# A change to a kernel

A Trainium2 kernel in raw Bass. Each change is traced through the code before it is run; then its result is given, and at the end why.

## The inputs

From the reference program:

~~~python
kernel_name = 'mk_adj_preln_d4_adj_r2_86c03c'
~~~

The reference program's inputs, by name, type and shape:

~~~text
x: float32 [4096, 64]
adj: float32 [4096, 4096]
L0_gnn_t: float32 [1]
L1_gnn_weight: float32 [64, 64]
L2_gnn_W: float32 [64, 64]
L2_gnn_b: float32 [64]
L3_gnn_W_gat: float32 [64, 64]
L3_gnn_a_gat: float32 [128, 1]
L3_gnn_w_ih_e: float32 [192, 128]
L3_gnn_w_hh_e: float32 [192, 64]
L3_gnn_b_ih_e: float32 [192]
L3_gnn_b_hh_e: float32 [192]
L3_gnn_w_ih_n: float32 [192, 64]
L3_gnn_w_hh_n: float32 [192, 64]
L3_gnn_b_ih_n: float32 [192]
L3_gnn_b_hh_n: float32 [192]
~~~

## The kernel

This version passes the check below. Parts that the changes do not touch are left out, as marked.

~~~python
from contextlib import ExitStack
import numpy as np
import concourse.bass as bass
from concourse import mybir
F32 = mybir.dt.float32
F32R = mybir.dt.float32r
BF16 = mybir.dt.bfloat16
ALU = mybir.AluOpType
ACT = mybir.ActivationFunctionType
AX_X = mybir.AxisListType.X
P = 128
EPS = 1e-5
F_CONST, B_CONST, R_CONST = 1.0, 0.1, 0.01
ALPHA = 0.2
NEG_INF = -9000000000000000.0
ABSENT = -3.0e38
def gnn_stack(nc, x, adj, bd1, w2s, b2, wgat_t2, a2, wih_n_t, b_in, we1, we2, haug, out):
    N, D = x.shape
    RT = N // P
    IT = 4
    BLK = IT * P
    NB = N // BLK
    NQ = 4
    QC = N // NQ
    NT = N // P
    NS = NT // 2
    SQ = NS // NQ
    G3 = 3 * D
    EV = G3 + 2
    GT = 4
    NG = NT // GT
    NSLOT = 4
    turned_dram = nc.dram_tensor("turned_adj", (NB, NG, P, GT * BLK), F32, kind="Internal").ap()
    turned_chunks = turned_dram.rearrange("b (q g) p n -> b q p g n", q=NQ)
    adj_blocks = adj.rearrange("(b t p) j -> b p t j", t=IT, p=P)
    x_rows = x.rearrange("(t p) d -> p t d", p=P)
    out_rows = out.rearrange("(b t p) d -> b p t d", t=IT, p=P)
    with ExitStack() as ctx:
        def sb(name, shape, dt=F32):
            return ctx.enter_context(nc.sbuf_tensor(name, shape, dt))
        def sem(name):
            return ctx.enter_context(nc.semaphore(name))
        PS = ctx.enter_context(nc.psum_tensor("PS", [P, 8, 512], F32))
        TURN, ACC_A, ACC_P, ACC_M, ACC_N, TAIL, TAIL2 = 0, 2, 3, 4, 5, 6, 7
        G4 = PS[:, 4:8, :]
        U4 = PS[:, 0:2, 0:2 * G3].rearrange("p b (h g) -> p b h g", h=2)
        G1, U1 = PS[:, 6:7, :], PS[:, 0, :]
        WIDE = 1
        nat = sb("nat", [P, NQ, IT, QC])
        chunk = nat[:].rearrange("p q t (k n) -> p q (t k) n", n=BLK)
        spill = sb("spill", [P, NSLOT * GT * BLK])
        groups = spill[:].rearrange("p (g k n) -> p g k n", g=NSLOT, k=GT)
        H3T = spill[0:D, 0:N]
# ... lines 54 to 57 left out
        X = sb("X", [P, RT, D])
        H_buf = sb("H_buf", [P, RT * 2 * D])
        H01 = H_buf[:].rearrange("p (t d) -> p t d", t=RT)
        H3 = H_buf[:, 0:RT * D].rearrange("p (t d) -> p t d", t=RT)
        RH, PN, NN, OO = (H_buf[:, RT * D + k * 2 * IT * D:RT * D + (k + 1) * 2 * IT * D]
                          .rearrange("p (k t d) -> p k t d", k=2, t=IT) for k in range(4))
        H2 = sb("H2", [P, RT, D])
        H3HL = sb("H3HL", [P, RT, 2 * D], F32R)
# ... lines 66 to 71 left out
        b2_sb = sb("b2_sb", [P, D])
# ... lines 73 to 83 left out
        LG = 8
        xc = sb("xc", [P, LG, D])
        sq = sb("sq", [P, LG, D])
        st = sb("st", [P, 5, LG])
        hrow = sb("hrow", [P, IT, D])
        wrow = sb("wrow", [P, IT, D])
# ... lines 90 to 100 left out
        V = sb("V", [P, IT, 3])
        E = sb("E", [P, IT, 3])
        sm = sb("sm", [P, 4, IT])
        row_term = sb("row_term", [P, 2, IT])
        pr = sb("pr", [P, IT, 2])
        T1 = sb("T1", [P, IT, G3])
        TH = sb("TH", [P, 2, IT, 2 * D])
# ... lines 108 to 110 left out
        nat_loaded = [sem(f"nat_loaded{i}") for i in range(NQ)]
# ... lines 112 to 115 left out
        turned = sem("turned")
        spilled = [sem(f"spilled{i}") for i in range(NSLOT)]
        step_used = sem("step_used")
        even_out = sem("even_out")
        odd_out = sem("odd_out")
        signs_done = sem("signs_done")
        above_done = sem("above_done")
# ... lines 123 to 127 left out
        var_ready = sem("var_ready")
        std_ready = sem("std_ready")
        h_ready = sem("h_ready")
        tail_ready = sem("tail_ready")
        rows_ready = sem("rows_ready")
        hT_made = sem("hT_made")
        hT_saved = sem("hT_saved")
# ... lines 135 to 150 left out
        block = ctx.enter_context(nc.Block())
        def over_blocks(eng, body, last_apart):
            body(0, True, False)
            with eng.Fori(1, NB - 1 if last_apart else NB) as b:
                body(b, False, False)
            if last_apart:
                body(NB - 1, False, True)
        def either_way(eng, pass3):
            eng.wait_ge(any_below_ready, 1)
            some = eng.value_load(any_below[0:1, 0:1], min_val=0, max_val=1)
            with eng.If(some != 0):
                pass3(True)
            with eng.Else():
                pass3(False)
        def sums_saved(b, below):
            return 2 * NB + b * (4 if below else 2)
        def group_free(eng, b, g):
            if not (isinstance(b, int) and b == 0 and g < NSLOT):
                eng.wait_ge(spilled[g % NSLOT], 16 * (b * (NG // NSLOT) + g // NSLOT))
        def all_spilled(eng):
            for k in range(NSLOT):
                eng.wait_ge(spilled[k], 16 * (NG // NSLOT) * NB)
        @block.sync
        def _(sp):
            for g in range(RT // LG):
                sp.dma_start(X[:, g * LG:(g + 1) * LG, :], x_rows[:, g * LG:(g + 1) * LG, :]).then_inc(x_loaded[g], 16)
            sp.dma_start(bd1_sb[:], bd1).then_inc(bd1_loaded, 16)
            def load_adj(b, q):
                sp.dma_start(nat[:, q, :, :], adj_blocks[b, :, :, q * QC:(q + 1) * QC]).then_inc(nat_loaded[q], 16)
            def spill_group(b, g):
                sp.wait_ge(even_out, b * NS + (g + 1) * GT // 2)
                sp.wait_ge(odd_out, b * NS + (g + 1) * GT // 2)
                sp.dma_start(turned_dram[b, g], spill[:, (g % NSLOT) * GT * BLK:(g % NSLOT + 1) * GT * BLK])\
                  .then_inc(spilled[g % NSLOT], 16)
            def load_turned(b, q):
                sp.dma_start(chunk[:, q, :, :].rearrange("p (g k) n -> p g (k n)", k=GT),
                             turned_chunks[b, q]).then_inc(nat_loaded[q], 16)
            for q in range(NQ):
                load_adj(0, q)
            with sp.Fori(1, NB) as b:
                for q in range(NQ):
                    spill_group(b - 1, 2 * q)
                    spill_group(b - 1, 2 * q + 1)
                    sp.wait_ge(turned, (b - 1) * NT + (q + 1) * 2 * SQ + 4)
                    load_adj(b, q)
            for g in range(NG):
                spill_group(NB - 1, g)
            for k in range(NSLOT):
                sp.wait_ge(spilled[k], 16 * (NG // NSLOT) * (NB - 1))
            sp.wait_ge(turned, NB * NT)
            sp.wait_ge(signs_done, NB * NQ * IT)
            sp.wait_ge(above_done, NB * NQ * IT)
            for q in range(NQ):
                load_turned(0, q)
            all_spilled(sp)
            for p in (1, 2):
                if p == 2:
                    for q in range(NQ):
                        sp.wait_ge(step_used, (NB - 1) * NS + (q + 1) * SQ)
                        load_turned(0, q)
                with sp.Fori(1, NB) as b:
                    for q in range(NQ):
                        sp.wait_ge(step_used, ((p - 1) * NB + b - 1) * NS + (q + 1) * SQ)
                        load_turned(b, q)
        @block.gpsimd
        def _(pool):
            nc.gpsimd.memset(ident[:], 0.0)
            pool.drain()
            nc.gpsimd.affine_select(out=ident[:], in_=ident[:], compare_op=ALU.not_equal, fill=1.0, base=0,
                                    pattern=[[-1, P]], channel_multiplier=1).then_inc(ident_made, 1)
            with nc.allow_non_contiguous_dma(reason="the diagonal"):
                loads = [(w2s_sb, w2s), (wg_sb, wgat_t2), (a2_sb, a2), (wn_sb, wih_n_t),
                         (we1_sb, we1), (we2_sb, we2), (haug_sb, haug),
                         (b2_sb, b2.to_broadcast([P, D])), (b_in_sb, b_in.to_broadcast([P, D]))]
                for dst, src in loads:
                    pool.dma_start(dst[:, 0:src.shape[1]], src).then_inc(w_loaded, 16)
                diag = bass.AP(tensor=adj.tensor, offset=adj.offset, ap=[[N + 1, P], [P * (N + 1), RT], [1, 1]])
                pool.dma_start(dN[:].rearrange("p (t o) -> p t o", o=1), diag).then_inc(w_loaded, 16)
            with pool.Fori(0, NB) as b:
                pool.wait_ge(out_ready, b * IT + IT)
                pool.dma_start(out_rows[b], X[:, bass.ds(b * IT, IT), :]).then_inc(stored, 16)
            pool.wait_ge(stored, 16 * NB)
        N_LOADS = 10
        @block.tensor
        def _(pe):
            def turn(b, s):
                if s % SQ == 0:
                    pe.wait_ge(nat_loaded[(s // SQ) % NQ], 16 * (b + s // NS + 1))
                for c in (2 * s, 2 * s + 1):
                    q, k = (c // (2 * SQ)) % NQ, c % (2 * SQ)
                    for it in range(IT):
                        ins = pe.transpose(PS[:, TURN + c % 2, it * P:(it + 1) * P],
                                           nat[:, q, it, k * P:(k + 1) * P], ident[:])
                    ins.then_inc(turned, 1)
            def products(p, b, s, below):
                cs = (2 * s, 2 * s + 1)
                for c in cs:
                    A = groups[:, (c // GT) % NSLOT, c % GT, :] if p == 0 else chunk[:, c // (2 * SQ), c % (2 * SQ), :]
                    if p == 0:
                        ins = pe.matmul(PS[:, ACC_A, :], H01[:, c, :], A, start=c == 0, stop=c == NT - 1)
                    else:
                        half = slice(D * (c % 2), D * (c % 2) + D)
                        ins = pe.matmul(PS[half, ACC_A, :], (H2, H3)[p - 1][:, c, :], A, start=c < 2, stop=c >= NT - 2)
                if p == 2:
                    if s == NS - 1:
                        ins.then_inc(sums_a, 1)
                    for c in cs if below else ():
                        half = slice(D * (c % 2), D * (c % 2) + D)
                        pe.matmul(PS[half, ACC_N, :], H3[:, c, :], low[:, c % 4, :], start=c < 2, stop=c >= NT - 2)
                    if s == 0 and not (isinstance(b, int) and b == 0):
                        pe.wait_ge(acc_saved, sums_saved(b, below))
                    for c in cs:
                        ins = pe.matmul(PS[:, ACC_P, :], H3HL[:, c, :], pos[:, c % 8, :], start=c == 0, stop=c == NT - 1)
                    for c in cs if below else ():
                        ins = pe.matmul(PS[:, ACC_M, :], H3HL[:, c, :], neg[:, c % 4, :], start=c == 0, stop=c == NT - 1)
                if p > 0:
                    ins.then_inc(step_used, 1)
                elif s == NS - 1:
                    ins.then_inc(acc_full, 1)
            def tail12(p, b):
                pe.wait_ge(acc_saved, p * NB + b + 1)
                for it in range(IT):
                    rows = saved[:, 0, it * P:(it + 1) * P]
                    w, n = ((bd1_sb, 2 * D), (w2s_sb, D))[p]
                    ins = pe.matmul(PS[:, TAIL, it * n:(it + 1) * n], rows, w[:], start=True, stop=True)
                ins.then_inc(tail_ready, 1)
            def turn_h3(b):
                for it in range(IT):
                    ins = pe.transpose(PS[0:D, TAIL2, it * P:(it + 1) * P], hrow[:, it, :], ident[:])
                ins.then_inc(hT_made, 1)
            def tail3(b, it, below):
                cols = slice(it * P, (it + 1) * P)
                if it == 0:
                    pe.wait_ge(acc_saved, sums_saved(b + 1, below))
                    pe.wait_ge(hT_block, b + 1)
                elif below:
                    pe.wait_ge(pn_ready, b * IT + it)
                G = G1[:, 0, :] if below else G4[:, it, :]
                U = U1[:, 0:G3] if below else U4[:, it // 2, it % 2, :]
                pe.matmul(G, hT[:, cols], haug_sb[:], start=True, stop=False, skip_group_check=True)
                pe.matmul(G[:, D:D + EV], saved[:, 1, cols], we1_sb[:], start=False, stop=not below, skip_group_check=True)
                if below:
                    pe.matmul(G[:, D:D + EV], saved[:, 2, cols], we2_sb[:], start=False, stop=True, skip_group_check=True)
                    pe.matmul(U1[:, G3:2 * G3], saved[:, 3, cols], v2_sb[:], start=True, stop=True)
                ins = pe.matmul(U, saved[:, 0, cols], v2_sb[:], start=True, stop=True)
                if below or it == IT - 1:
                    ins.then_inc(tail_ready, 1)
            def widen_diag(b):
                pe.wait_ge(diag_made, b + 1)
                pe.matmul(PS[0:D, WIDE, :], ones[:], diag_sq[:].rearrange("p t q -> p (t q)"),
                          start=True, stop=True).then_inc(diag_wide, 1)
            def pass_block(p, below=False):
                def body(b, first, last):
                    for s in range(NS):
                        if p == 0:
                            pe.wait_ge(even_out, b * NS + s + 1)
                            pe.wait_ge(odd_out, b * NS + s + 1)
                            if not (last and s == NS - 1):
                                turn(b, s + 1)
                        elif s % SQ == 0:
                            pe.wait_ge(nat_loaded[s // SQ], 16 * (p * NB + b + 1))
                        if p == 2 and s == 0:
                            widen_diag(b)
                        if s == 0 and not first:
                            pe.wait_ge(acc_saved, p * NB + b if p < 2 else sums_saved(b - 1, below) + (2 if below else 1))
                        if first and p == 0 and (2 * s) % LG == 0:
                            pe.wait_ge(h_ready, 2 * s // LG + 1)
                        if first and p > 0 and s == 0:
                            pe.wait_ge(rows_ready, p * NB)
                        if p == 2:
                            pe.wait_ge(masked, b * NS + s + 1)
                        if not first and p == 1 and s == 8:
                            pe.wait_ge(rows_ready, NB + b)
                        products(p, b, s, below)
                        if not first and p < 2 and s == 2:
                            tail12(p, b - 1)
                        if not first and p == 1 and s == 8:
                            turn_h3(b - 1)
                        if not first and p == 2 and s in ((1, 4, 7, 10) if below else (1, 2, 3, 4)):
                            tail3(b - 1, (s - 1) // (3 if below else 1), below)
                return body
            pe.wait_ge(ident_made, 1)
            pe.wait_ge(consts_made, 1)
# ... lines 334 to 336 left out
            pe.wait_ge(w_loaded, 16 * N_LOADS)
            pe.matmul(PS[:, TAIL2, 0:2], wg_sb[:], a2_sb[:], start=True, stop=True)
            pe.matmul(PS[:, TAIL2, 2:2 + G3], wg_sb[:], wn_sb[:], start=True, stop=True).then_inc(prod_made, 1)
            tail12(0, NB - 1)
            pe.wait_ge(below_counted, 1)
            pe.matmul(PS[0:1, TAIL2, 0:1], below_p[:], ones[:, 0:1], start=True, stop=True).then_inc(below_summed, 1)
            over_blocks(pe, pass_block(1), False)
            tail12(1, NB - 1)
            pe.wait_ge(rows_ready, 2 * NB)
            turn_h3(NB - 1)
            pe.wait_ge(hT_saved, NB)
            def pass3(below):
                over_blocks(pe, pass_block(2, below), False)
                for it in range(IT):
                    tail3(NB - 1, it, below)
            either_way(pe, pass3)
        @block.scalar
        def _(act):
            def out_even(b, s):
                g, k = divmod(2 * s, GT)
                act.wait_ge(turned, b * NT + 2 * s + 1)
                if k == 0:
                    group_free(act, b, g)
                nc.scalar.copy(groups[:, g % NSLOT, k, :], PS[:, TURN, :]).then_inc(even_out, 1)
            def count_signs(b, s, first):
                q, it = s // SQ, s % SQ
                act.drain()
                if s == 0 and not first:
                    act.wait_ge(counts_taken, b)
                nc.scalar.activation(junk_a[:], nat[:, q, it, :], ACT.Sign,
                                     accum_out=sgn_blk[:, it, q:q + 1]).then_inc(signs_done, 1)
            def save(p, b):
                act.wait_ge(*((acc_full, b + 1) if p == 0 else (step_used, (b + 1) * NS)))
                nc.scalar.copy(saved[:, 0, :], PS[:, ACC_A, :]).then_inc(acc_saved, 1)
            def deviations(n_before, tiles):
                act.wait_ge(var_ready, n_before + 1)
                nc.scalar.activation(st[:, 3, 0:tiles], st[:, 2, 0:tiles], ACT.Sqrt, bias=eps_sb[:],
                                     scale=1.0 / D).then_inc(std_ready, 1)
            def save_h3t(b):
                act.wait_ge(hT_made, b + 1)
                nc.scalar.copy(H3T[:, bass.ds(b * BLK, BLK)], PS[0:D, TAIL2, :]).then_inc(hT_saved, 1)
            def fetch_hT(b):
                nc.scalar.copy(hT[0:D, :], H3T[:, bass.ds(b * BLK, BLK)]).then_inc(hT_block, 1)
            def a1(u, G, n):
                act.wait_ge(v_ready, u + 1)
                nc.scalar.activation(E[:, 0:n, :], V[:, 0:n, :], ACT.Exp)
                nc.scalar.activation(TH[:, 0, 0:n, :], G[:, :, D:3 * D], ACT.Tanh, scale=0.5).then_inc(e_ready, 1)
            def a2_(u, U, n):
                act.wait_ge(p_ready, u + 1)
                for k in range(n):
                    src = U[:, 0:G3] if n == 1 else U[:, k // 2, k % 2, :]
                    ins = nc.scalar.activation(T1[:, k, :], src, ACT.Copy, scale=pr[:, k, 0:1])
                ins.then_inc(t_ready, 1)
            def a3(u, n):
                act.wait_ge(g_ready, u + 1)
                nc.scalar.activation(TH[:, 1, 0:n, :], T1[:, 0:n, 0:2 * D], ACT.Tanh, scale=0.5).then_inc(r_ready, 1)
            def a4(u, n):
                act.wait_ge(pn_ready, u + 1)
                nc.scalar.activation(NN[:, :, 0:n, :], PN[:, :, 0:n, :], ACT.Tanh).then_inc(n_ready, 1)
# ... lines 396 to 412 left out
            def pass_block(p, below=False):
                def body(b, first, last):
                    for s in range(NS):
                        if p == 0:
                            out_even(b, s)
                        if not first and s == 0 and p < 2:
                            save(p, b - 1)
                        if p == 0 and first and s // SQ + 1 < RT // LG and s % 2 == 0:
                            deviations(2 * (s // SQ + 1) + s % SQ // 2, LG)
                        if p == 0:
                            count_signs(b, s, first)
                        if not first and p < 2 and s == 5:
                            deviations(2 * (RT // LG) + p * NB + b - 1, IT)
                        if not first and p == 1 and s == 10:
                            save_h3t(b - 1)
                        if p == 2:
                            if not first:
                                tail3_step(b - 1, s, below)
                            if s == (NS - 2 if below else 9):
                                fetch_hT(b)
                return body
            act.wait_ge(consts_made, 1)
            for n in range(2):
                deviations(n, LG)
            over_blocks(act, pass_block(0), True)
            save(0, NB - 1)
            deviations(2 * (RT // LG) + NB - 1, IT)
            all_spilled(act)
            over_blocks(act, pass_block(1), False)
            save(1, NB - 1)
# ... lines 443 to 445 left out
            def pass3(below):
                over_blocks(act, pass_block(2, below), False)
                for s in range(NS):
                    tail3_step(NB - 1, s, below)
            either_way(act, pass3)
        @block.vector
        def _(dve):
            def wide(col, n):
                return col.rearrange("p (t o) -> p t o", o=1).to_broadcast([P, n, D])
            def norm_a(src, tiles):
                dve.tensor_reduce(st[:, 0, 0:tiles], src, AX_X, ALU.add)
                dve.drain()
                dve.tensor_scalar(st[:, 1, 0:tiles], st[:, 0, 0:tiles], 1.0 / D, None, ALU.mult)
                dve.drain()
                dve.tensor_tensor(xc[:, 0:tiles, :], src, wide(st[:, 1, 0:tiles], tiles), ALU.subtract)
                dve.drain()
                dve.tensor_tensor(sq[:, 0:tiles, :], xc[:, 0:tiles, :], xc[:, 0:tiles, :], ALU.mult)
                dve.drain()
                dve.tensor_reduce(st[:, 2, 0:tiles], sq[:, 0:tiles, :], AX_X, ALU.add).then_inc(var_ready, 1)
            def norm_b(dst, tiles, n_before):
                dve.wait_ge(std_ready, n_before + 1)
                dve.reciprocal(st[:, 4, 0:tiles], st[:, 3, 0:tiles])
                dve.drain()
                return dve.scalar_tensor_tensor(dst, xc[:, 0:tiles, :], 0.0, wide(st[:, 4, 0:tiles], tiles),
                                                ALU.max, ALU.mult)
            def out_odd(b, s):
                g, k = divmod(2 * s + 1, GT)
                dve.wait_ge(turned, b * NT + 2 * s + 2)
                if k == 1:
                    group_free(dve, b, g)
                dve.tensor_copy(groups[:, g % NSLOT, k, :], PS[:, TURN + 1, :]).then_inc(odd_out, 1)
            def count_above(b, s):
                q, it = s // SQ, s % SQ
                dve.drain()
                dve.tensor_scalar(junk_v[:], nat[:, q, it, :], 0.0, None, ALU.is_gt, ALU.add,
                                  accum_out=pos_blk[:, it, q:q + 1]).then_inc(above_done, 1)
            def take_counts(b):
                dve.drain()
                dve.wait_ge(signs_done, (b + 1) * NQ * IT)
                dve.tensor_reduce(sgn_n[:, bass.ds(b * IT, IT)], sgn_blk[:], AX_X, ALU.add)
                dve.tensor_reduce(pos_n[:, bass.ds(b * IT, IT)], pos_blk[:], AX_X, ALU.add).then_inc(counts_taken, 1)
            def tail1_a(b):
                t = bass.ds(b * IT, IT)
                dve.wait_ge(tail_ready, b + 1)
                Q = PS[:, TAIL, :].rearrange("p (t n) -> p t n", t=IT)
                dve.tensor_tensor(wrow[:], Q[:, :, 0:D], H01[:, t, 0:D], ALU.mult)
                dve.tensor_tensor(X[:, t, :], X[:, t, :], Q[:, :, D:2 * D], ALU.add)
                dve.drain()
                dve.tensor_reduce(row_term[:, 0, :], wrow[:], AX_X, ALU.add)
                dve.drain()
                dve.tensor_scalar(row_term[:, 1, :], row_term[:, 0, :], -R_CONST, F_CONST, ALU.mult, ALU.add)
                dve.drain()
                dve.tensor_tensor(X[:, t, :], X[:, t, :], wide(row_term[:, 1, :], IT), ALU.add)
                dve.drain()
                norm_a(X[:, t, :], IT)
            def tail1_b(b):
                norm_b(H2[:, bass.ds(b * IT, IT), :], IT, 2 * (RT // LG) + b).then_inc(rows_ready, 1)
            def tail2_a(b):
                t = bass.ds(b * IT, IT)
                dve.wait_ge(tail_ready, NB + b + 1)
                Q = PS[:, TAIL, 0:IT * D].rearrange("p (t n) -> p t n", t=IT)
                dve.tensor_tensor(X[:, t, :], X[:, t, :], b2_sb[:].rearrange("p (o d) -> p o d", o=1).to_broadcast([P, IT, D]), ALU.add)
                dve.drain()
                dve.tensor_tensor(X[:, t, :], X[:, t, :], Q, ALU.add)
                dve.drain()
                norm_a(X[:, t, :], IT)
            def tail2_b(b):
                t = bass.ds(b * IT, IT)
                norm_b(hrow[:], IT, 2 * (RT // LG) + NB + b)
                dve.drain()
                dve.tensor_copy(H3[:, t, :], hrow[:])
                dve.tensor_copy(H3HL[:, t, 0:D], hrow[:])
                dve.drain()
                dve.tensor_tensor(H3HL[:, t, D:2 * D], hrow[:], H3HL[:, t, 0:D].bitcast(F32), ALU.subtract).then_inc(rows_ready, 1)
            def mask(b, s, below):
                b, s = b + s // NS, s % NS
                if s % SQ == 0:
                    dve.wait_ge(nat_loaded[s // SQ], 16 * (2 * NB + b + 1))
                dve.wait_ge(step_used, NB * NS + b * NS + s + 1 - (2 if below else 4))
                cs = (2 * s, 2 * s + 1)
                for c in cs:
                    A = chunk[:, c // (2 * SQ), c % (2 * SQ), :]
                    ins = dve.tensor_scalar(pos[:, c % 8, :], A, 0.0, None, ALU.is_gt)
                for c in cs if below else ():
                    A = chunk[:, c // (2 * SQ), c % (2 * SQ), :]
                    dve.tensor_scalar(neg[:, c % 4, :], A, 0.0, None, ALU.is_lt)
                    dve.tensor_scalar(low[:, c % 4, :], A, 0.0, None, ALU.min)
                if below:
                    dve.drain()
                for c in cs if below else ():
                    A = chunk[:, c // (2 * SQ), c % (2 * SQ), :]
                    ins = dve.tensor_scalar(A, A, 0.0, None, ALU.max)
                ins.then_inc(masked, 1)
            def make_diag(b):
                dve.tensor_tensor(diag_sq[:], ident[:].rearrange("p (o q) -> p o q", o=1).to_broadcast([P, IT, P]),
                                  dN[:, bass.ds(b * IT, IT)].rearrange("p (t o) -> p t o", o=1).to_broadcast([P, IT, P]),
                                  ALU.mult).then_inc(diag_made, 1)
            def own_terms(b, below):
                dve.drain()
                dve.wait_ge(diag_wide, b + 1)
                W = PS[0:D, WIDE, :]
                for k, op in ((0, ALU.max), (1, ALU.is_gt), (2, ALU.is_lt), (3, ALU.min))[:4 if below else 2]:
                    dve.scalar_tensor_tensor(own[0:D, k, :], W, 0.0, H3T[:, bass.ds(b * BLK, BLK)], op, ALU.mult)
            def save3(b, below):
                dve.drain()
                dve.wait_ge(sums_a, b + 1)
                for n, (k, bank) in enumerate(((0, ACC_A), (3, ACC_N), (1, ACC_P), (2, ACC_M)) if below
                                              else ((0, ACC_A), (1, ACC_P))):
                    if n == 1:
                        dve.wait_ge(step_used, (NB + b + 1) * NS)
                    dve.tensor_tensor(saved[:, k, :], PS[:, bank, :], own[:, k, :], ALU.subtract).then_inc(acc_saved, 1)
            def last_dim(ap, n, w):
                return ap.rearrange("p (t o) -> p t o", o=1).to_broadcast([P, n, w])
            def d1(u, t, G, n):
                dve.wait_ge(tail_ready, 2 * NB + u + 1)
                ev = G[:, :, 4 * D:4 * D + 2]
                dve.tensor_scalar(V[:, 0:n, 0:2], ev, ALPHA, None, ALU.mult)
# ... lines 563 to 569 left out
                dve.drain()
                dve.tensor_tensor(V[:, 0:n, :], V[:, 0:n, :], last_dim(sm[:, 0, 0:n], n, 3), ALU.subtract).then_inc(v_ready, 1)
            def d2(u, t, n):
                dve.wait_ge(e_ready, u + 1)
                dve.tensor_tensor(V[:, 0:n, :], E[:, 0:n, :], cnt[:, t, :], ALU.mult)
                dve.drain()
                dve.tensor_reduce(sm[:, 1, 0:n], V[:, 0:n, :], AX_X, ALU.add)
                dve.drain()
                dve.reciprocal(sm[:, 2, 0:n], sm[:, 1, 0:n])
                dve.drain()
                dve.tensor_tensor(pr[:, 0:n, :], E[:, 0:n, 0:2], last_dim(sm[:, 2, 0:n], n, 2), ALU.mult).then_inc(p_ready, 1)
            def d3(u, G, n, below):
                dve.wait_ge(t_ready, u + 1)
                if below:
                    dve.scalar_tensor_tensor(T1[:, 0, :], U1[:, G3:2 * G3], pr[:, 0, 1:2], T1[:, 0, :], ALU.mult, ALU.add)
                    dve.drain()
                dve.tensor_tensor(T1[:, 0:n, 0:2 * D], T1[:, 0:n, 0:2 * D], G[:, :, 6 * D:8 * D], ALU.add).then_inc(g_ready, 1)
                dve.tensor_tensor(T1[:, 0:n, 2 * D:G3], T1[:, 0:n, 2 * D:G3],
                                  b_in_sb[:].rearrange("p (o d) -> p o d", o=1).to_broadcast([P, n, D]), ALU.add)
            def d4(u, G, n):
                dve.wait_ge(r_ready, u + 1)
                for k, hn in ((0, G[:, :, 0:D]), (1, G[:, :, 5 * D:6 * D])):
                    dve.scalar_tensor_tensor(RH[:, k, 0:n, :], TH[:, k, 0:n, 0:D], 1.0, hn, ALU.add, ALU.mult)
                dve.drain()
                dve.scalar_tensor_tensor(PN[:, 1, 0:n, :], RH[:, 1, 0:n, :], 0.5, T1[:, 0:n, 2 * D:G3], ALU.mult, ALU.add)
                dve.scalar_tensor_tensor(PN[:, 0, 0:n, :], RH[:, 0, 0:n, :], 0.5, G[:, :, 3 * D:4 * D], ALU.mult, ALU.add)\
                    .then_inc(pn_ready, 1)
            def d5(u, t, n):
                dve.wait_ge(n_ready, u + 1)
                for k in range(2):
                    dve.tensor_tensor(OO[:, k, 0:n, :], H3[:, t, :], NN[:, k, 0:n, :], ALU.subtract)
                dve.drain()
                for k in range(2):
                    dve.scalar_tensor_tensor(OO[:, k, 0:n, :], TH[:, k, 0:n, D:2 * D], 1.0, OO[:, k, 0:n, :], ALU.add, ALU.mult)
            def d6(t, n):
                dve.drain()
                dve.tensor_tensor(OO[:, 0, 0:n, :], OO[:, 0, 0:n, :], OO[:, 1, 0:n, :], ALU.add)
                dve.tensor_tensor(NN[:, 0, 0:n, :], NN[:, 0, 0:n, :], NN[:, 1, 0:n, :], ALU.add)
                dve.drain()
                dve.scalar_tensor_tensor(RH[:, 0, 0:n, :], OO[:, 0, 0:n, :], 0.5, NN[:, 0, 0:n, :], ALU.mult, ALU.add)
                dve.drain()
                dve.tensor_tensor(RH[:, 1, 0:n, :], RH[:, 0, 0:n, :], last_dim(dN[:, t], n, D), ALU.mult)
                dve.drain()
                dve.tensor_tensor(X[:, t, :], X[:, t, :], RH[:, 1, 0:n, :], ALU.add).then_inc(out_ready, n)
            def tail3_step(b, s, below):
                if below:
# ... lines 616 to 628 left out
                if k == 2:
                    d4(u, G, n)
                if k == (2 if below else 3):
                    d5(u, t, n)
                if k == (2 if below else 4):
                    d6(t, n)
            def pass_block(p, below=False):
                def body(b, first, last):
                    for s in range(NS):
                        if p == 0:
                            out_odd(b, s)
                        if p == 0 and first and (g := s // SQ + 1) < RT // LG:
                            if s % SQ == 0:
                                first_norm(g)
                            if s % SQ == 2:
                                second_norm(g)
                        if p == 0:
                            count_above(b, s)
                            if s == NS - 1:
                                take_counts(b)
                        if p < 2 and not first and s == 3:
                            (tail1_a, tail2_a)[p](b - 1)
                        if p < 2 and not first and s == 6:
                            (tail1_b, tail2_b)[p](b - 1)
                        if p == 2:
                            if s == 0 and not first:
                                save3(b - 1, below)
                            ahead = 0 if below else 2
                            if first and s == 0:
                                for k in range(ahead):
                                    mask(b, k, below)
                            if s == 1:
                                own_terms(b, below)
                            if not (last and s + ahead >= NS):
                                mask(b, s + ahead, below)
                            if not first:
                                tail3_step(b - 1, s, below)
                            if s == 5 and not last:
                                make_diag(b + 1)
                return body
            def first_norm(g):
                t = slice(g * LG, (g + 1) * LG)
                dve.wait_ge(x_loaded[g], 16)
                norm_a(X[:, t, :], LG)
                norm_b(H01[:, t, 0:D], LG, 2 * g)
                dve.drain()
                dve.scalar_tensor_tensor(X[:, t, :], H01[:, t, 0:D], -B_CONST, X[:, t, :], ALU.mult, ALU.add)
            def second_norm(g):
                t = slice(g * LG, (g + 1) * LG)
                dve.drain()
                norm_a(X[:, t, :], LG)
                norm_b(H01[:, t, D:2 * D], LG, 2 * g + 1).then_inc(h_ready, 1)
            def take_products():
                dve.wait_ge(w_loaded, 16 * N_LOADS)
                dve.wait_ge(prod_made, 1)
                for w, k in ((we1_sb, 0), (we2_sb, 1)):
                    dve.tensor_copy(w[:, G3:G3 + 1], PS[:, TAIL2, k:k + 1])
                    dve.tensor_copy(w[:, G3 + 1:EV], PS[:, TAIL2, 1 - k:2 - k])
                dve.tensor_copy(v2_sb[:], PS[:, TAIL2, 2:2 + G3])
            def count_rows():
                dve.drain()
                dve.tensor_scalar(dsign[:, 0, :], dN[:], 0.0, None, ALU.is_gt)
                dve.tensor_scalar(dsign[:, 1, :], dN[:], 0.0, None, ALU.is_lt)
                dve.tensor_tensor(sgn_n[:], pos_n[:], sgn_n[:], ALU.subtract)
                dve.drain()
                dve.tensor_reduce(below_p[:], sgn_n[:], AX_X, ALU.add).then_inc(below_counted, 1)
                dve.tensor_tensor(cnt[:, :, 0], pos_n[:], dsign[:, 0, :], ALU.subtract)
                dve.tensor_tensor(cnt[:, :, 1], sgn_n[:], dsign[:, 1, :], ALU.subtract)
                dve.drain()
                dve.tensor_tensor(sgn_n[:], cnt[:, :, 0], cnt[:, :, 1], ALU.add)
                dve.tensor_scalar(pen[:], cnt[:, :, 0:2], 0.0, ABSENT, ALU.is_equal, ALU.mult)
                dve.drain()
                dve.tensor_scalar(cnt[:, :, 2], sgn_n[:], -1.0, float(N), ALU.mult, ALU.add)
                dve.wait_ge(below_summed, 1)
                dve.tensor_scalar(any_below[:], PS[0:1, TAIL2, 0:1], 0.0, None, ALU.not_equal).then_inc(any_below_ready, 1)
            dve.memset(eps_sb[:], EPS)
            dve.memset(ones[:], 1.0)
            dve.memset(hT[:], 1.0)
            dve.memset(V[:], NEG_INF).then_inc(consts_made, 1)
            first_norm(0)
            second_norm(0)
            over_blocks(dve, pass_block(0), True)
            tail1_a(NB - 1)
            tail1_b(NB - 1)
            take_products()
            count_rows()
            over_blocks(dve, pass_block(1), False)
            tail2_a(NB - 1)
            tail2_b(NB - 1)
            all_spilled(dve)
            dve.memset(own, 0.0)
            make_diag(0)
            dve.wait_ge(hT_saved, NB)
            def pass3(below):
                over_blocks(dve, pass_block(2, below), True)
                save3(NB - 1, below)
                for s in range(NS):
                    tail3_step(NB - 1, s, below)
            either_way(dve, pass3)
def kernel(**inputs):
    import concourse.bacc as bacc
    from concourse.bass_utils import run_bass_kernel_spmd
    a = {k: np.asarray(v) for k, v in inputs.items()}
    D = a["x"].shape[1]
# ... lines 733 to 759 left out
    for name, v in arrays.items():
        v = np.ascontiguousarray(v)
        maps[f"in_{name}"] = v
        args.append(nc.dram_tensor(f"in_{name}", v.shape, mybir.dt.from_np(v.dtype), kind="ExternalInput").ap())
    out = nc.dram_tensor("out", a["x"].shape, F32, kind="ExternalOutput").ap()
# ... lines 765 to 768 left out
~~~

## The check

Each version is built for the chip and then run in the instruction-level simulator with its race detector on. The run must end, and the outputs must be finite and agree with the reference within bounds. A version can fail by a data race, a semaphore race, a deadlock, NaN or inf, wrong values, a read of memory that it has not written, or a refusal by the build. The simulator fills memory that was never written with NaN and refuses most reads of bytes that still belong to an earlier tile.

## Change 1, to the kernel above

~~~diff
--- before.py
+++ after.py
@@ -167,9 +167,15 @@
         def group_free(eng, b, g):
             if not (isinstance(b, int) and b == 0 and g < NSLOT):
                 eng.wait_ge(spilled[g % NSLOT], 16 * (b * (NG // NSLOT) + g // NSLOT))
-        def all_spilled(eng):
-            for k in range(NSLOT):
-                eng.wait_ge(spilled[k], 16 * (NG // NSLOT) * NB)
+        def all_spilled(eng, slots=range(NSLOT)):
+            for k in slots:
+                eng.wait_ge(spilled[k], 16 * ((NG // NSLOT) * NB - 1))
+        def block_of(p, i):
+            return i if p != 1 else NB - 1 - i
+        def step_of(p, s):
+            return s if p != 1 else (s + NS // 2) % NS
+        def loads_done(p, i, q):
+            return 16 * (p * NB + i + 1 - (0 if p == 0 else p - 1 + (q >= NQ // 2)))
         @block.sync
         def _(sp):
             for g in range(RT // LG):
@@ -193,25 +199,27 @@
                     spill_group(b - 1, 2 * q + 1)
                     sp.wait_ge(turned, (b - 1) * NT + (q + 1) * 2 * SQ + 4)
                     load_adj(b, q)
-            for g in range(NG):
+            for g in range(NG - NSLOT):
                 spill_group(NB - 1, g)
-            for k in range(NSLOT):
-                sp.wait_ge(spilled[k], 16 * (NG // NSLOT) * (NB - 1))
-            sp.wait_ge(turned, NB * NT)
-            sp.wait_ge(signs_done, NB * NQ * IT)
-            sp.wait_ge(above_done, NB * NQ * IT)
             for q in range(NQ):
-                load_turned(0, q)
-            all_spilled(sp)
-            for p in (1, 2):
-                if p == 2:
-                    for q in range(NQ):
-                        sp.wait_ge(step_used, (NB - 1) * NS + (q + 1) * SQ)
-                        load_turned(0, q)
-                with sp.Fori(1, NB) as b:
-                    for q in range(NQ):
-                        sp.wait_ge(step_used, ((p - 1) * NB + b - 1) * NS + (q + 1) * SQ)
-                        load_turned(b, q)
+                if q < NQ // 2:
+                    all_spilled(sp, (2 * q, 2 * q + 1))
+                sp.wait_ge(turned, min((NB - 1) * NT + (q + 1) * 2 * SQ + 4, NB * NT))
+                if q == NQ - 1:
+                    sp.wait_ge(signs_done, NB * NQ * IT)
+                    sp.wait_ge(above_done, NB * NQ * IT)
+                load_turned(NB - 1 if q < NQ // 2 else NB - 2, q)
+            for q in range(NQ // 2):
+                sp.wait_ge(step_used, NS // 2 + (q + 1) * SQ)
+                load_turned(NB - 2, q)
+            with sp.Fori(2, NB) as i:
+                for k in range(NQ):
+                    sp.wait_ge(step_used, (i - 1) * NS + (k + 1) * SQ)
+                    load_turned(block_of(1, i), (k + NQ // 2) % NQ)
+            with sp.Fori(1, NB) as b:
+                for q in range(NQ):
+                    sp.wait_ge(step_used, (NB + b - 1) * NS + (q + 1) * SQ)
+                    load_turned(b, q)
         @block.gpsimd
         def _(pool):
             nc.gpsimd.memset(ident[:], 0.0)
@@ -231,6 +239,7 @@
                 pool.dma_start(out_rows[b], X[:, bass.ds(b * IT, IT), :]).then_inc(stored, 16)
             pool.wait_ge(stored, 16 * NB)
         N_LOADS = 10
+        TAIL_STEPS = (3, 4, 5, 6, 7, 9)
         @block.tensor
         def _(pe):
             def turn(b, s):
@@ -242,15 +251,16 @@
                         ins = pe.transpose(PS[:, TURN + c % 2, it * P:(it + 1) * P],
                                            nat[:, q, it, k * P:(k + 1) * P], ident[:])
                     ins.then_inc(turned, 1)
-            def products(p, b, s, below):
-                cs = (2 * s, 2 * s + 1)
+            def products(p, b, s, below, first):
+                kept = p == 1 and first and s < NS // 2
+                cs = (2 * step_of(p, s), 2 * step_of(p, s) + 1)
                 for c in cs:
-                    A = groups[:, (c // GT) % NSLOT, c % GT, :] if p == 0 else chunk[:, c // (2 * SQ), c % (2 * SQ), :]
+                    A = groups[:, (c // GT) % NSLOT, c % GT, :] if p == 0 or kept else chunk[:, c // (2 * SQ), c % (2 * SQ), :]
                     if p == 0:
                         ins = pe.matmul(PS[:, ACC_A, :], H01[:, c, :], A, start=c == 0, stop=c == NT - 1)
                     else:
                         half = slice(D * (c % 2), D * (c % 2) + D)
-                        ins = pe.matmul(PS[half, ACC_A, :], (H2, H3)[p - 1][:, c, :], A, start=c < 2, stop=c >= NT - 2)
+                        ins = pe.matmul(PS[half, ACC_A, :], (H2, H3)[p - 1][:, c, :], A, start=s == 0, stop=s == NS - 1)
                 if p == 2:
                     if s == NS - 1:
                         ins.then_inc(sums_a, 1)
@@ -307,8 +317,9 @@
                             pe.wait_ge(odd_out, b * NS + s + 1)
                             if not (last and s == NS - 1):
                                 turn(b, s + 1)
-                        elif s % SQ == 0:
-                            pe.wait_ge(nat_loaded[s // SQ], 16 * (p * NB + b + 1))
+                        elif s % SQ == 0 and not (p == 1 and first and s < NS // 2):
+                            q = step_of(p, s) // SQ
+                            pe.wait_ge(nat_loaded[q], loads_done(p, b, q))
                         if p == 2 and s == 0:
                             widen_diag(b)
                         if s == 0 and not first:
@@ -319,12 +330,12 @@
                             pe.wait_ge(rows_ready, p * NB)
                         if p == 2:
                             pe.wait_ge(masked, b * NS + s + 1)
-                        if not first and p == 1 and s == 8:
+                        if not first and p == 1 and s == 12:
                             pe.wait_ge(rows_ready, NB + b)
-                        products(p, b, s, below)
+                        products(p, b, s, below, first)
                         if not first and p < 2 and s == 2:
                             tail12(p, b - 1)
-                        if not first and p == 1 and s == 8:
+                        if not first and p == 1 and s == 12:
                             turn_h3(b - 1)
                         if not first and p == 2 and s in ((1, 4, 7, 10) if below else (1, 2, 3, 4)):
                             tail3(b - 1, (s - 1) // (3 if below else 1), below)
@@ -374,7 +385,7 @@
                                      scale=1.0 / D).then_inc(std_ready, 1)
             def save_h3t(b):
                 act.wait_ge(hT_made, b + 1)
-                nc.scalar.copy(H3T[:, bass.ds(b * BLK, BLK)], PS[0:D, TAIL2, :]).then_inc(hT_saved, 1)
+                nc.scalar.copy(H3T[:, bass.ds(block_of(1, b) * BLK, BLK)], PS[0:D, TAIL2, :]).then_inc(hT_saved, 1)
             def fetch_hT(b):
                 nc.scalar.copy(hT[0:D, :], H3T[:, bass.ds(b * BLK, BLK)]).then_inc(hT_block, 1)
             def a1(u, G, n):
@@ -421,9 +432,9 @@
                             deviations(2 * (s // SQ + 1) + s % SQ // 2, LG)
                         if p == 0:
                             count_signs(b, s, first)
-                        if not first and p < 2 and s == 5:
+                        if not first and p < 2 and s == TAIL_STEPS[-1]:
                             deviations(2 * (RT // LG) + p * NB + b - 1, IT)
-                        if not first and p == 1 and s == 10:
+                        if not first and p == 1 and s == 13:
                             save_h3t(b - 1)
                         if p == 2:
                             if not first:
@@ -484,43 +495,57 @@
                 dve.wait_ge(signs_done, (b + 1) * NQ * IT)
                 dve.tensor_reduce(sgn_n[:, bass.ds(b * IT, IT)], sgn_blk[:], AX_X, ALU.add)
                 dve.tensor_reduce(pos_n[:, bass.ds(b * IT, IT)], pos_blk[:], AX_X, ALU.add).then_inc(counts_taken, 1)
-            def tail1_a(b):
+            def norm_step(src, tiles, k):
+                dve.drain()
+                if k == 0:
+                    dve.tensor_reduce(st[:, 0, 0:tiles], src, AX_X, ALU.add)
+                    dve.drain()
+                    dve.tensor_scalar(st[:, 1, 0:tiles], st[:, 0, 0:tiles], 1.0 / D, None, ALU.mult)
+                if k == 1:
+                    dve.tensor_tensor(xc[:, 0:tiles, :], src, wide(st[:, 1, 0:tiles], tiles), ALU.subtract)
+                    dve.drain()
+                    dve.tensor_tensor(sq[:, 0:tiles, :], xc[:, 0:tiles, :], xc[:, 0:tiles, :], ALU.mult)
+                if k == 2:
+                    dve.tensor_reduce(st[:, 2, 0:tiles], sq[:, 0:tiles, :], AX_X, ALU.add).then_inc(var_ready, 1)
+            def tail1_step(b, k):
                 t = bass.ds(b * IT, IT)
-                dve.wait_ge(tail_ready, b + 1)
-                Q = PS[:, TAIL, :].rearrange("p (t n) -> p t n", t=IT)
-                dve.tensor_tensor(wrow[:], Q[:, :, 0:D], H01[:, t, 0:D], ALU.mult)
-                dve.tensor_tensor(X[:, t, :], X[:, t, :], Q[:, :, D:2 * D], ALU.add)
-                dve.drain()
-                dve.tensor_reduce(row_term[:, 0, :], wrow[:], AX_X, ALU.add)
-                dve.drain()
-                dve.tensor_scalar(row_term[:, 1, :], row_term[:, 0, :], -R_CONST, F_CONST, ALU.mult, ALU.add)
-                dve.drain()
-                dve.tensor_tensor(X[:, t, :], X[:, t, :], wide(row_term[:, 1, :], IT), ALU.add)
-                dve.drain()
-                norm_a(X[:, t, :], IT)
-            def tail1_b(b):
-                norm_b(H2[:, bass.ds(b * IT, IT), :], IT, 2 * (RT // LG) + b).then_inc(rows_ready, 1)
-            def tail2_a(b):
-                t = bass.ds(b * IT, IT)
-                dve.wait_ge(tail_ready, NB + b + 1)
-                Q = PS[:, TAIL, 0:IT * D].rearrange("p (t n) -> p t n", t=IT)
-                dve.tensor_tensor(X[:, t, :], X[:, t, :], b2_sb[:].rearrange("p (o d) -> p o d", o=1).to_broadcast([P, IT, D]), ALU.add)
-                dve.drain()
-                dve.tensor_tensor(X[:, t, :], X[:, t, :], Q, ALU.add)
-                dve.drain()
-                norm_a(X[:, t, :], IT)
-            def tail2_b(b):
-                t = bass.ds(b * IT, IT)
-                norm_b(hrow[:], IT, 2 * (RT // LG) + NB + b)
-                dve.drain()
-                dve.tensor_copy(H3[:, t, :], hrow[:])
-                dve.tensor_copy(H3HL[:, t, 0:D], hrow[:])
-                dve.drain()
-                dve.tensor_tensor(H3HL[:, t, D:2 * D], hrow[:], H3HL[:, t, 0:D].bitcast(F32), ALU.subtract).then_inc(rows_ready, 1)
+                if k == 0:
+                    dve.wait_ge(tail_ready, b + 1)
+                    Q = PS[:, TAIL, :].rearrange("p (t n) -> p t n", t=IT)
+                    dve.tensor_tensor(wrow[:], Q[:, :, 0:D], H01[:, t, 0:D], ALU.mult)
+                    dve.tensor_tensor(X[:, t, :], X[:, t, :], Q[:, :, D:2 * D], ALU.add)
+                if k == 1:
+                    dve.drain()
+                    dve.tensor_reduce(row_term[:, 0, :], wrow[:], AX_X, ALU.add)
+                    dve.drain()
+                    dve.tensor_scalar(row_term[:, 1, :], row_term[:, 0, :], -R_CONST, F_CONST, ALU.mult, ALU.add)
+                    dve.drain()
+                    dve.tensor_tensor(X[:, t, :], X[:, t, :], wide(row_term[:, 1, :], IT), ALU.add)
+                if k in (2, 3, 4):
+                    norm_step(X[:, t, :], IT, k - 2)
+                if k == 5:
+                    norm_b(H2[:, t, :], IT, 2 * (RT // LG) + b).then_inc(rows_ready, 1)
+            def tail2_step(i, k):
+                t = bass.ds(block_of(1, i) * IT, IT)
+                if k == 0:
+                    dve.wait_ge(tail_ready, NB + i + 1)
+                    Q = PS[:, TAIL, 0:IT * D].rearrange("p (t n) -> p t n", t=IT)
+                    dve.tensor_tensor(X[:, t, :], X[:, t, :], b2_sb[:].rearrange("p (o d) -> p o d", o=1).to_broadcast([P, IT, D]), ALU.add)
+                    dve.drain()
+                    dve.tensor_tensor(X[:, t, :], X[:, t, :], Q, ALU.add)
+                if k in (2, 3, 4):
+                    norm_step(X[:, t, :], IT, k - 2)
+                if k == 5:
+                    norm_b(hrow[:], IT, 2 * (RT // LG) + NB + i)
+                    dve.drain()
+                    dve.tensor_copy(H3[:, t, :], hrow[:])
+                    dve.tensor_copy(H3HL[:, t, 0:D], hrow[:])
+                    dve.drain()
+                    dve.tensor_tensor(H3HL[:, t, D:2 * D], hrow[:], H3HL[:, t, 0:D].bitcast(F32), ALU.subtract).then_inc(rows_ready, 1)
             def mask(b, s, below):
                 b, s = b + s // NS, s % NS
                 if s % SQ == 0:
-                    dve.wait_ge(nat_loaded[s // SQ], 16 * (2 * NB + b + 1))
+                    dve.wait_ge(nat_loaded[s // SQ], loads_done(2, b, s // SQ))
                 dve.wait_ge(step_used, NB * NS + b * NS + s + 1 - (2 if below else 4))
                 cs = (2 * s, 2 * s + 1)
                 for c in cs:
@@ -642,14 +667,12 @@
                                 first_norm(g)
                             if s % SQ == 2:
                                 second_norm(g)
+                        if p < 2 and not first and s in TAIL_STEPS:
+                            (tail1_step, tail2_step)[p](b - 1, TAIL_STEPS.index(s))
                         if p == 0:
                             count_above(b, s)
                             if s == NS - 1:
                                 take_counts(b)
-                        if p < 2 and not first and s == 3:
-                            (tail1_a, tail2_a)[p](b - 1)
-                        if p < 2 and not first and s == 6:
-                            (tail1_b, tail2_b)[p](b - 1)
                         if p == 2:
                             if s == 0 and not first:
                                 save3(b - 1, below)
@@ -708,13 +731,13 @@
             first_norm(0)
             second_norm(0)
             over_blocks(dve, pass_block(0), True)
-            tail1_a(NB - 1)
-            tail1_b(NB - 1)
+            for k in range(len(TAIL_STEPS)):
+                tail1_step(NB - 1, k)
             take_products()
             count_rows()
             over_blocks(dve, pass_block(1), False)
-            tail2_a(NB - 1)
-            tail2_b(NB - 1)
+            for k in range(len(TAIL_STEPS)):
+                tail2_step(NB - 1, k)
             all_spilled(dve)
             dve.memset(own, 0.0)
             make_diag(0)
~~~

### Trace

1. The diff, hunk by hunk.
 - `all_spilled` takes a slot list and now waits for one spill fewer per slot. `block_of`, `step_of` and `loads_done` are new.
 - Sync queue: the last block spills only groups 0..3. Pass 1 loads run in reverse block order, and pass 2 no longer reloads block 0. This touches `nat`, `turned_dram`, `spilled`, `turned`, `step_used` and `nat_loaded`.
 - `TAIL_STEPS` is new.
 - `products` and the PE body: the rotated step, `kept` reading `groups`, start/stop by `s`, `loads_done` waits, and `turn_h3` at 12.
 - ScalarE: `save_h3t` goes to a reversed block at s 13, and `deviations` moves to s 9.
 - VectorE: the tails are split into six steps, `mask` waits by `loads_done`, and the tail now precedes `count_above`.

2. Sizes. The loop spills groups 2q and 2q+1 for four q, so NG=8, NT=32, N=4096, NB=8, NS=16, SQ=4. Halves of 2D=128 partitions give D=64. `spill` has four slots of 2048 columns, and `H3T` covers slots 0 and 1.

3. Spill counts. Each slot gets two spills per block for blocks 0..6 (14), plus one from `for g in range(NG - NSLOT)`, making 15. `all_spilled` waits for 16*(2*8-1)=240, which is exactly reachable. `group_free` for block 7, g=4..7, waits for 16*(14+1)=240, met by groups 0..3 of block 7. No spill follows in those slots, and no later `out_even` or `out_odd` refills them, so groups 4..7 (chunks 16..31) stay in place.

4. Are the DRAM reads behind their writes? `load_turned(7,0)` reads groups 0 and 1 after `all_spilled(sp, (0, 1))`. `load_turned(7,1)` reads groups 2 and 3 after slots 2 and 3. `load_turned(6,2)` and `load_turned(6,3)` read block 6 groups 4..7, the 14th spill of their slots, and all slots have reached 15 by then. The Trainium skill's DMA page demands the full completion increment. Only one spill per slot is in flight, because `group_free` holds the refill, so 240 means all landed.

5. Do the early loads overwrite `nat` while pass 0 still reads it? For q=0 the wait is 224+12=236, so steps 4 and 5 of block 7 are turned. `turn(b, 5)` is issued after `even_out` and `odd_out` pass step 4. Those copies follow `count_signs` and `count_above` of step 3 on in-order queues (the skill calls ScalarE and VectorE strict FIFO). q=1 gives 244 and q=2 gives 252, by the same reasoning. q=3 gives min(260,256)=256, with `signs_done` and `above_done` in full. Moving the tail step before `count_above(s)` leaves `count_above(s)` ahead of `out_odd(s+1)`. The order holds.

6. `nat_loaded` values. Each quarter has 8 loads after pass 0. Pass 1, quarters 0,1: block 7 is load 9, block 6 load 10, block 0 load 16. `loads_done(1,i,q)` gives 16*(9+i): 9, 10, ..., 16. Quarters 2,3: block 6 is load 9 and block 0 is load 15. The formula gives 16*(8+i), so i=1 gives 9 and i=7 gives 15. Pass 2, b=0: 16 and 15, the block-0 data still in place. b=1: 17 and 16, the next loads. b=7: 23 and 22. All agree, and the conditional binds `p - 1 + (q >= ...)` together as needed.

7. Are quarters freed before reload? In pass 1 block i=0, steps 0..7 use `groups`, 8..11 use quarter 0 and 12..15 quarter 1. The sync waits are 12 and 16, which match. For i=2, k=0 the wait is 16+4=20: block i=1 steps 0..3 used quarter 2, and the load goes to quarter (0+2)%4=2 with block 5. For i=7, k=3: 96+16=112, quarter 1, block 0. Pass 2 b=1, q=0 waits for (8+0)*16+4=132. Each wait covers the last reader of the quarter.

8. Is block 0 intact for pass 2? Pass 1 writes nothing to `nat`. The in-place `max` in `mask` comes after `tail2_step(7, ...)`, whose `tail_ready` comes from `tail12(1, NB - 1)`, behind all pass-1 matmuls. Closed.

9. The kept operand. Step s=0 maps to 8, chunks 16 and 17, slot (16//4)%4=0, group 4. s=7 gives chunks 30 and 31, slot 3, group 7. The writers are `out_even`/`out_odd` of block 7, and the PE waited for `even_out` and `odd_out` up to 128 in pass 0. Both views are fp32 of [128,512]. Does a later write reach these slots too soon? `save_h3t(0)` writes `H3T` columns 3584..4095 after `hT_made`>=1, from a transpose at step 12 of the next block, and the skill says matmuls complete in order. `own` is cleared after the last tail. The lines naming any further views of `spill` are left out.

10. Accumulation. With rotation the first step has c=16 and 17, so `c < 2` would be wrong there. `start=s == 0` opens both partition halves, and `stop` is at s=15. The two halves occupy different quadrants of the bank. Pass 2 has `step_of`=s, so nothing changes.

11. Reversed rows. `tail2_step` uses block 7-i for X, H3 and H3HL. `save_h3t` uses the same mapping, and `fetch_hT` and `own_terms` later read by true block. `hrow` is local to the iteration. `rows_ready` at s=12 wants 8+b, the count after i=b-1. The act lines after pass 1 are partly left out, so their call of `save_h3t` cannot be checked; the mapping sits inside the function.

12. The split tails. Steps 3,4,5,6,7,9 run k=0..5. k=1 starts with a drain before reading `wrow` and X, and each `norm_step` starts with one. `sq` is drained before k=4, and `norm_b` waits for `std_ready`. Between them only `out_odd` and `count_above` run, on other printed buffers. k=1 of tail 2 is empty, and k=2 drains after the X write.

13. Is there a cycle at s=9? VectorE waits for `std_ready` after `out_odd(9)`. ScalarE posts it after `out_even(9)`, `count_signs(9)` and `var_ready`, which VectorE gave at s=7. Chunk 18 was turned at PE step 8. No cycle. In pass 1 the PE waits at 12 for rows whose source, `tail12`, was issued at 2, and `save` needs only the previous block's steps. Next block's `deviations` follows `save_h3t`, so TAIL2 is read before its next transpose.

14. PSUM readers: TAIL is read at k=0 as before, and its next writer stands behind later VectorE increments. The first pass-1 write of ACC_A follows `tail12(0, 7)`, which waited for its save.

15. One operand is a new form: `NB - 1 - i` with a loop variable, used in slices and as a DRAM index. Passing code subtracts only from the variable; nothing printed shows the builder refusing the form, so it remains a small doubt.

16. Weighing: the riskiest new access is the PE read of `groups` in pass 1, closed by `for g in range(NG - NSLOT)` leaving those slots alone and by `hT_made` before `H3T` is written. Counts, frees and drains all match. The forecast is a pass, with leftover doubt on the unseen aliases and the reversed expression.

Verdict before the run: it passes the check (chance of passing: 85 in 100).

### Result

The version produced NaN or inf.

~~~text
NonfiniteError: turned_adj has 524288 nan elements, 100%
~~~

## Trying a fix

The message reports `turned_adj` all NaN over 524288 elements. That is 128 * 2 * 2048, two whole groups, the size of one `load_turned` read. The change set off the fault with `for g in range(NG - NSLOT)`: groups 4..7 of block 7 never reach DRAM. Pass 1 takes them from `groups` through `kept`, but the last `sp.Fori(1, NB)` still calls `load_turned(b, q)` for every quarter, so b=7, q=2 reads groups 4 and 5 unwritten; q=3 would read 6 and 7. A repair has to write these four groups, hold their slots until the writes land, and hold the pass 2 reads. Spilling after the early loads keeps the early start of pass 1; ScalarE, VectorE and the sync queue then need the full 256, while the early loads still need 240.

~~~diff
--- before.py
+++ after.py
@@ -168,7 +168,7 @@
             if not (isinstance(b, int) and b == 0 and g < NSLOT):
                 eng.wait_ge(spilled[g % NSLOT], 16 * (b * (NG // NSLOT) + g // NSLOT))
-        def all_spilled(eng, slots=range(NSLOT)):
+        def all_spilled(eng, slots=range(NSLOT), missing=0):
             for k in slots:
-                eng.wait_ge(spilled[k], 16 * ((NG // NSLOT) * NB - 1))
+                eng.wait_ge(spilled[k], 16 * ((NG // NSLOT) * NB - missing))
         def block_of(p, i):
             return i if p != 1 else NB - 1 - i
@@ -204,5 +204,5 @@
             for q in range(NQ):
                 if q < NQ // 2:
-                    all_spilled(sp, (2 * q, 2 * q + 1))
+                    all_spilled(sp, (2 * q, 2 * q + 1), 1)
                 sp.wait_ge(turned, min((NB - 1) * NT + (q + 1) * 2 * SQ + 4, NB * NT))
                 if q == NQ - 1:
@@ -210,4 +210,6 @@
                     sp.wait_ge(above_done, NB * NQ * IT)
                 load_turned(NB - 1 if q < NQ // 2 else NB - 2, q)
+            for g in range(NG - NSLOT, NG):
+                spill_group(NB - 1, g)
             for q in range(NQ // 2):
                 sp.wait_ge(step_used, NS // 2 + (q + 1) * SQ)
@@ -217,4 +219,5 @@
                     sp.wait_ge(step_used, (i - 1) * NS + (k + 1) * SQ)
                     load_turned(block_of(1, i), (k + NQ // 2) % NQ)
+            all_spilled(sp)
             with sp.Fori(1, NB) as b:
                 for q in range(NQ):
~~~

Every group is now written once, and each slot's sixteenth spill brings its count to 256. The sync queue issues it after its own wait for 240, so earlier waits are not crossed. The full waits precede the `H3T` writes, the clearing of `own` and the pass 2 loads. ScalarE waits before pass 1, but of its work the spills need only copies and counts it has already made, so no cycle appears. Unseen aliases of `spill` and late pass 2 steps remain the risk. Chance of passing: 89 in 100.

The patched version passed the check.

The pass confirms that storing groups 4..7 of block 7 cures the fault; the patched version was not run on a chip. Pass 1 still starts from the kept slots. What it gives up is the skipped store, and ScalarE now waits for it before pass 1, though by the printed lines a wait before the first `save_h3t` would do. The added `all_spilled(sp)` repeats an order that VectorE's wait, `masked` and `step_used` already give; no run tested it alone.

## Why change 1 failed

The deciding rule, that every byte a load reads from `turned_dram` must first be written, comes from the check and the code. Before the change, `for g in range(NG)` stored all eight groups of the last block, and `all_spilled(sp)` with the full count stood ahead of the later loads.

A chip would be harmed: the code puts no adjacency of this run in those bytes, so pass 2 would use whatever was there.

The trace in hindsight. Step 3 found that groups 4..7 "stay in place" and no further spill follows, but never asked who reads their DRAM copy later. Step 4 asked "Are the DRAM reads behind their writes?" and tested only the loads of block 7 quarters 0 and 1 and block 6 quarters 2 and 3. Step 6 reached "b=7: 23 and 22" in pass 2 but counted semaphores only, assuming the source existed. Running `load_turned(b, q)` at b=7, q=2 against `range(NG - NSLOT)` would have shown the gap. Step 16 then called that same shortened loop part of what closes the risk.

Step 8's "Pass 1 writes nothing to `nat`" is also wrong as worded: the pass 1 `load_turned` DMAs write it, although its last loads are the block 0 data that pass 2 needs. Step 15's doubt that the builder might refuse the reversed expression is answered: the failing version was built and ran as far as a NaN, and the patched version keeps the form and passes.

To carry over. When a change stops storing part of a scratch tensor because one pass reads it on chip, list every later read of that tensor and compare each trip, the last included, with the parts still stored; matching semaphore counts of the loads say nothing about whether their source was written.
